# A change to a kernel

A Trainium2 kernel in raw Bass. Each change is traced through the code before it is run; then its result is given, and at the end why.

## The inputs

From the reference program:

~~~python
kernel_name = 'mk_conv_preact_d1_conv_nchw128_13a5b9'
~~~

The reference program's inputs, by name, type and shape:

~~~text
x: float32 [2, 128, 256, 256]
L0_conv_D: float32 [1, 128]
L0_conv_A_re0: float32 [128, 64]
L0_conv_A_im0: float32 [128, 64]
L0_conv_C_re0: float32 [2, 128, 64]
L0_conv_C_im0: float32 [2, 128, 64]
L0_conv_log_dt0: float32 [128]
L0_conv_A_re1: float32 [128, 64]
L0_conv_A_im1: float32 [128, 64]
L0_conv_C_re1: float32 [2, 128, 64]
L0_conv_C_im1: float32 [2, 128, 64]
L0_conv_log_dt1: float32 [128]
~~~

## The kernel

This version passes the check below. Parts that the changes do not touch are left out, as marked.

~~~python
import math
from contextlib import ExitStack
import concourse.bass as bass
from concourse import mybir
ALU = mybir.AluOpType
ACT = mybir.ActivationFunctionType
AX = mybir.AxisListType
F32 = mybir.dt.float32
F16 = mybir.dt.float16
I32 = mybir.dt.int32
P = 128
B, C, L = 2, 128, 256
N = 64
GC = 4
G = C // GC
UNITS = G * B
PAIRS = UNITS * 2
LOW, HIGH = 32, 8
ENT = LOW + HIGH
PART = 16
# ... lines 21 to 32 left out
Z_SCALE = 2.0 ** -15
# ... lines 34 to 37 left out
TWO_PI = 2.0 * math.pi
# ... lines 39 to 43 left out
SPLIT_LEAD = 3
# ... lines 45 to 49 left out
def conv_block(nc, x, D, params, coefs, out):
# ... lines 51 to 54 left out
    with ctx:
        def sb(name, shape, dt=F32, where=ctx):
            return where.enter_context(nc.sbuf_tensor(name, shape, dt))
        def pb(name, shape, where=ctx):
            return where.enter_context(nc.psum_tensor(name, shape, F32))
        def sem(name):
            return ctx.enter_context(nc.semaphore(name))
        x_sb = sb("x_sb", [P, 8, GC, 2 * L])
        W = sb("W", [P, 2, GC * 4, W_COLS], F16)
        d_bc = sb("d_bc", [P, C])
        y_bc = sb("y_bc", [P, C])
        ones = sb("ones", [P, P])
        eps_gn = sb("eps_gn", [P, 1])
        bst = sb("bst", [P, 2, 2, GC, 6])
        st = sb("st", [P, 2, 6])
        negm = sb("negm", [P, 2, 2])
        sq = sb("sq", [P, 2, 2])
# ... lines 72 to 76 left out
        t_coef = sb("t_coef", [P, 4, 2, 2, GC])
        turned = sb("turned", [P, 14, P])
        ident = sb("ident", [P, P])
# ... lines 80 to 83 left out
        ang = sb("ang", [P, 2, ENT * 2 * PART])
        osc = sb("osc", [P, 2, ENT * 2 * PART])
        g_a = sb("g_a", [P, 2, 2 * HIGH * 2 * PART])
        g_b = sb("g_b", [P, 2, 2 * HIGH * 2 * PART])
        krow = sb("krow", [P, 2 * HIGH, LOW])
        v16 = sb("v16", [P, 2, 2 * L], F16)
        l1 = sb("l1", [P, 1])
        rl1 = sb("rl1", [P, 1])
        l1_diag = sb("l1_diag", [P, P])
        y_half = sb("y_half", [P, PART])
        u_sb = sb("u_sb", [P, 4, 4, 2, P])
        xh = sb("xh", [P, 4, 4, 2, P], F16)
        xl = sb("xl", [P, 4, 4, 2, P], F16)
# ... lines 97 to 103 stand in the diff
        dt_pow = sb("dt_pow", [P, 2], where=gen)
        th = sb("th", [P, 2, 2 * N], where=gen)
        tau = sb("tau", [P, 2, 2 * N], where=gen)
        turns = sb("turns", [P, 2, 2 * N], where=gen)
        em = sb("em", [P, 2 * N], where=gen)
        ep = sb("ep", [P, 2 * N], where=gen)
        sin1 = sb("sin1", [P, 2 * N], where=gen)
# ... lines 111 to 131 stand in the diff
        gen_ps = pb("gen_ps", [P, 512])
        s_par = sem("modes_loaded")
        s_c = sem("coefficients_loaded")
        s_dbc = sem("d_broadcast")
        s_const = sem("constants_ready")
        s_dconst = sem("vector_constants_ready")
        s_v = sem("vector_chain")
        s_dt = sem("dt_ready")
        s_xz = sem("xz_ready")
        s_sqr = sem("squares_of_a_ready")
        s_tau = sem("tau_ready")
# ... lines 143 to 152 stand in the diff
        g_ang = sem("angles_ready")
        g_whole = sem("whole_turns_ready")
        g_frac = sem("fractions_ready")
        g_sine = sem("sines_ready")
        g_expo = sem("exponents_ready")
# ... lines 158 to 176 left out
        agg_done = sem("agg_done")
        stat_ps = sem("partition_sums_in_psum")
        negm_done = sem("negm_done")
        dev_done = sem("dev_done")
# ... lines 181 to 195 left out
        def x_pair(n):
            c = 2 * (n % 2)
            return x_sb[:, n // 2 % 8, c:c + 2, :]
# ... lines 199 to 201 left out
            return 2 * gg + 2 if gg < 2 else gg + 4
        def table(buf, c, i):
            return flat(buf, c, i).rearrange("p (e a h) -> p e a h", a=2, h=PART)
        def flat(buf, c, i):
            lo, hi = PIECES[i]
# ... lines 207 to 214 stand in the diff
            lo, hi = PIECES[i]
            rows = slice(2, 4) if i == 0 else slice(0, 2)
            return of_part(rows, c, hi - lo), per_entry(slice(0, HIGH) if i == 0 else slice(lo - HIGH, hi - HIGH))
        def exponent_operands(c, i):
            lo, hi = PIECES[i]
            return of_part(slice(4, 6), c, hi - lo), per_entry(
                slice(LOW, LOW + HIGH) if i == 0 else slice(lo - HIGH, hi - HIGH))
        def factor(c, kind, k):
            r = 6 + 4 * kind + 2 * k
            return of_part(slice(r, r + 2), c, HIGH)
        def g_of(buf, c):
            return buf[:, c % 2, :].rearrange("p (k e a h) -> p k e a h", k=2, e=HIGH, a=2)
        swapped = gen_ps[:, 0:HIGH * 2 * PART].rearrange("p (e a h) -> p e a h", e=HIGH, a=2)
        def timetable(j):
            for c in range(1, PARTS):
                at, r = (SECOND, j) if c == 1 else (LATER, j - THIRD_BEGINS - PART * (c - 2))
# ... lines 231 to 236 left out
        def _(sp):
            sp.dma_start(a_in[:, :], params).then_inc(s_par, 16)
            def load_x(U):
                sp.dma_start(x_sb[:, U % 8], x_v[U % 2, U // 2]).then_inc(x_loaded[U % 8], 16)
            def w_rows(g, first, last):
                return bass.AP(v_dram, (g * GC * 4 + first) * (2 * L),
                               [[2, P], [2 * L, last - first], [1, W_COLS]])
            def load_w(g):
                sp.dma_start(W[:, g % 2, :, :], w_rows(g, 0, GC * 4)).then_inc(w_loaded[g % 2], 16)
            def store_rows(c):
                sp.wait_ge(g_vhi, 2 * c + 2)
                sp.wait_ge(g_vlo, 2 * c + 2)
                for q in range(STRIPS):
                    ch = PART * c + PART // 2 * (q % 2)
                    sp.dma_start(v_dram.ap()[ch:ch + PART // 2, q // 2].rearrange("h l m -> h (l m)"),
                                 v16[32 * q:32 * q + PART // 2, :, :].rearrange("h l m -> h (l m)")).then_inc(g_vout, 16)
            sp.dma_start(c_in[:, :, :, :, :].rearrange("p i c a n -> p (i c a n)"), coefs).then_inc(s_c, 16)
# ... lines 254 to 267 left out
            for U in range(UNITS):
                if U + 8 < UNITS:
                    sp.wait_ge(u_done, 2 * U + 2)
                    sp.wait_ge(t_done, 2 * U + 2)
                    load_x(U + 8)
                if U:
                    sp.wait_ge(y_done, 4 * U)
                    sp.dma_start(out_v[(U - 1) % 2, (U - 1) // 2], t_sb[:, (U - 1) % 4, :, :]
                                 ).then_inc(stored[(U - 1) % 4], 16)
                if U == 6:
                    store_rows(1)
                if U % 8 == 6 and U > 6 and U // 8 + 1 < PARTS:
                    store_rows(U // 8 + 1)
                if U % 2 == 0 and U and U // 2 + 1 < G:
                    sp.wait_ge(s2_done, 4 * U)
                    if U % 8 == 6:
                        sp.wait_ge(g_vout, 16 * STRIPS * (U // 8 + 2))
                    load_w(U // 2 + 1)
            for c in (0, 2):
                sp.wait_ge(y_done, 2 * PAIRS - 2 + c)
# ... lines 288 to 291 left out
        def _(pool):
            pool.memset(ident[:, :], 0.0).then_inc(s_const, 1)
            pool.memset(ones[:, :], 1.0 / P).then_inc(s_const, 1)
# ... lines 295 to 297 left out
            pool.iota(steps[:, LOW:LOW + HIGH], pattern=[[LOW, HIGH]], base=0, channel_multiplier=0,
                      allow_small_or_imprecise_dtypes=True).then_inc(s_const, 1)
            pool.wait_ge(s_const, 5)
            pool.affine_select(out=ident[:, :], in_=ident[:, :], compare_op=ALU.not_equal, fill=1.0,
                               base=0, pattern=[[-1, P]], channel_multiplier=1).then_inc(s_const, 1)
# ... lines 303 to 328 stand in the diff
                m, r = negm[:, q, :], nw[:, q, 6:8]
                d = d_bc[:, GC * gg:GC * gg + GC].unsqueeze(1).to_broadcast([P, 2, GC])
                def wide(col):
                    return col.unsqueeze(2).to_broadcast([P, 2, GC])
                pool.wait_ge(rec_done, gg + 1)
# ... lines 334 to 337 left out
                pool.tensor_scalar(nw[:, q, 4:6], nw[:, q, 2:4], -0.5, 1.5, ALU.mult, ALU.add).then_inc(nw_done, 1)
# ... lines 339 to 343 left out
                pool.wait_ge(nw_done, gg * 6 + 6)
                pool.tensor_tensor(t_coef[:, gg % 4, 1, :, :], t_coef[:, gg % 4, 0, :, :], wide(m), ALU.mult
                                   ).then_inc(coef_done, 1)
                pool.wait_ge(coef_done, gg * 3 + 1)
                pool.tensor_scalar(t_coef[:, gg % 4, 0, :, :], t_coef[:, gg % 4, 0, :, :], 1.0, None, ALU.add
# ... lines 349 to 362 stand in the diff
                    ins = pool.tensor_scalar(t_sb[:, U % 4, c, :], x_sb[:, U % 8, c, :],
                                             t_coef[:, kk, 0, b, c:c + 1], t_coef[:, kk, 1, b, c:c + 1],
                                             ALU.mult, ALU.add)
                ins.then_inc(t_done, 1)
            def angles(c, i):
                pool.wait_ge(g_tab, 3 * c - 3)
                of, by = angle_operands(c, i)
                tt(table(ang, c, i), of, by, ALU.mult).then_inc(g_ang, 1)
            def exponents(c, i):
                pool.wait_ge(g_frac, 3 * c + i + 1)
                of, by = exponent_operands(c, i)
                tt(table(ang, c, i), of, by, ALU.mult).then_inc(g_expo, 1)
            def products(c, i):
                pool.wait_ge(g_mod, 3 * c + i + 1)
                pool.wait_ge(g_sine, 3 * c + i + 1)
                tt(flat(osc, c, i), flat(osc, c, i), flat(ang, c, i), ALU.mult).then_inc(g_tab, 1)
            def part_a(c, k):
                pool.wait_ge(g_tab, 3 * c + 1)
                pool.wait_ge(g_mode, c - 1)
                tt(g_of(g_a, c)[:, k], high(c), factor(c, 0, k), ALU.mult).then_inc(g_ga, 1)
            def part_sum(c, k):
                pool.wait_ge(g_gb, 2 * c + k + 1)
                pool.wait_ge(g_ga, 2 * c + k + 1)
                tt(g_of(g_a, c)[:, k], g_of(g_a, c)[:, k], g_of(g_b, c)[:, k], ALU.add).then_inc(g_sum, 1)
            def tables(j):
                for c, at, r in timetable(j):
# ... lines 389 to 391 left out
                        part_a(c, k)
                    for k in counted(at["sum"], r):
                        part_sum(c, k)
                    for i in counted(at["ang"], r):
                        angles(c, i)
# ... lines 397 to 424 stand in the diff
            act.activation(kw[:, 0, :], a_re, ACT.Square).then_inc(s_sqr, 1)
# ... lines 426 to 443 stand in the diff
                act.wait_ge(g_frac, 3 * c + i + 1)
                act.activation(flat(osc, c, i), flat(osc, c, i), ACT.Sin, bias=phase_2pi[:, 0:1],
                               scale=-TWO_PI).then_inc(g_sine, 1)
            def moduli(c, i):
                act.wait_ge(g_expo, 3 * c + i + 1)
                act.activation(flat(ang, c, i), flat(ang, c, i), ACT.Exp).then_inc(g_mod, 1)
            def root(gg):
                q = gg % 2
                ps = 8 * ((gg + 1) % 2)
                act.wait_ge(stat_ps, dev_count(gg))
                act.activation(ve[:, q, :], st_ps[:, ps + 4:ps + 6], ACT.Identity, bias=eps_gn[:, 0:1]
# ... lines 455 to 457 left out
            def deviation(gg):
                q = gg % 2
                means = st_ps[:, 8 * q:8 * q + 4].rearrange("p (u s) -> p u s", s=2)[:, :, 0]
                act.wait_ge(stat_ps, mean_count(gg))
                act.activation(negm[:, q, :], means, ACT.Copy, scale=-1.0).then_inc(negm_done, 1)
                act.wait_ge(negm_done, gg + 1)
                for u in range(2):
                    act.activation(sq[:, q, u:u + 1], st[:, q, 2 * u:2 * u + 1], ACT.Square,
                                   bias=negm[:, q, u:u + 1]).then_inc(dev_done, 1)
                act.wait_ge(dev_done, gg * 4 + 2)
                for u in range(2):
                    act.activation(st[:, 1 - q, 4 + u:5 + u], sq[:, q, u:u + 1], ACT.Identity,
                                   bias=st[:, q, 2 * u + 1:2 * u + 2]).then_inc(dev_done, 1)
            def split(n):
                if n >= PAIRS:
                    return
                kk, b = n // 4 % 4, n // 2 % 2
                act.wait_ge(coef_done, 3 * (n // 4) + 3)
                if n >= 4:
                    act.wait_ge(xl_done, n - 3)
                act.activation(u_sb[:, n % 4],
                               x_pair(n).rearrange("p c (s q t) -> p (c s) t q", s=2, t=2),
                               ACT.Identity, bias=u_coef[:, kk, 1, b:b + 1], scale=u_coef[:, kk, 0, b:b + 1]
                               ).then_inc(u_done, 1)
                act.wait_ge(u_done, n + 1)
                if n >= 4:
                    act.wait_ge(s1_done, n - 3)
                act.activation(xh[:, n % 4], u_sb[:, n % 4], ACT.Copy).then_inc(xh_done, 1)
            def z_hi(n):
                if n >= PAIRS:
# ... lines 488 to 491 left out
                act.activation(zh[:, n % 2], z_ps[:, n % 2].rearrange("p i (a r t) -> p (i a) t r", a=2, t=2)
                               [:, :, ::-1, ::-1], ACT.Copy, scale=Z_SCALE).then_inc(zh_done, 1)
            def tables(j):
                for c, at, r in timetable(j):
                    for i in counted(at["sine"], r):
# ... lines 497 to 535 stand in the diff
            deviation(1)
            for j in range(PAIRS):
                if j and j % 4 == 0 and j // 4 + 1 < G:
                    root(j // 4 + 1)
                split(j + SPLIT_LEAD)
# ... lines 541 to 543 left out
                if j == 2:
                    deviation(2)
                if j and j % 4 == 0 and j // 4 + 2 < G:
                    deviation(j // 4 + 2)
                tables(j)
        @block.tensor
# ... lines 550 to 560 stand in the diff
                pe.matmul(st_ps[:, 8 * q + 4:8 * q + 6], ones[:, :], st[:, q, 4:6], start=True, stop=True
# ... lines 562 to 568 stand in the diff
            def first_product(n):
                if n >= PAIRS:
                    return
                g = n // 4
# ... lines 573 to 581 left out
                for i in range(2):
                    row = 4 * (2 * (n % 2) + i)
                    for t in range(2):
                        n_mm = 0
                        for s in range(2):
                            for u, half in ((xh, 0), (xh, 1), (xl, 0)):
                                ins = pe.matmul(z_ps[:, n % 2, i, L * t:L * t + L], u[:, n % 4, 2 * i + s, t, :],
                                                W[:, g % 2, row + half, s:s + L], start=n_mm == 0, stop=n_mm == 5)
                                n_mm += 1
                ins.then_inc(s1_done, 1)
            def second_product(n):
# ... lines 593 to 596 left out
                for i in range(2):
                    row = 4 * (2 * (n % 2) + i) + 2
                    if n:
                        pe.wait_ge(y_done, 2 * n - 1 + i)
                    for s in range(2):
                        n_mm = 0
                        for t in range(2):
                            for z, half in ((zh, 0), (zh, 1), (zl, 0)):
                                ins = pe.matmul(y_ps[:, i, L * s:L * s + L], z[:, n % 2, 2 * i + t, s, :],
                                                W[:, w, row + half, t:t + L], start=n_mm == 0, stop=n_mm == 5)
                                n_mm += 1
# ... lines 608 to 614 stand in the diff
                pe.wait_ge(g_ybc, 2 * c)
                pe.matmul(gen_ps[:, 0:HIGH * 2 * PART], swap[:, :], flat(osc, c, 0), start=True, stop=True
                          ).then_inc(g_swap, 1)
            def mode_sums(c):
                half = PART // 2
                low = osc[:, c % 2, HIGH * 2 * PART:].rearrange("p (e a h) -> p e a h", a=2, h=PART)
                pe.wait_ge(g_tab, 3 * c + 3)
                pe.wait_ge(g_sum, 2 * c + 2)
                for h in range(half):
                    for q in range(STRIPS):
                        hh = half * (q % 2) + h
                        ins = pe.matmul(gen_ps[32 * q:32 * q + 32, 2 * HIGH * h:2 * HIGH * h + 2 * HIGH],
                                        low[:, :, q // 2, hh], g_of(g_a, c)[:, :, :, q // 2, hh], start=True, stop=True)
                ins.then_inc(g_mode, 1)
            def y_factor(c):
                pe.wait_ge(g_l1, 4 * c + 4)
                pe.matmul(gen_ps[:, 0:P], ones[:, :], l1_diag[:, :], start=True, stop=True).then_inc(g_yps, 1)
            def tables(j):
                for c, at, r in timetable(j):
                    if r == at["swap"]:
                        exchange(c)
                    if r == at["mode"]:
                        mode_sums(c)
# ... lines 638 to 668 stand in the diff
            for j in range(PAIRS):
                if j and j % 4 == 0 and j // 4 + 1 < G:
                    if j // 4 + 2 < G:
                        both_sums(j // 4 + 2)
                    else:
                        dev_sum(j // 4 + 1)
                first_product(j + 1)
                if j == 0:
                    dev_sum(1)
                tables(j)
                second_product(j)
                if j == 1:
                    mean_sum(2)
        @block.vector
        def _(dve):
            count = [0]
            def chain(ins):
                count[0] += 1
                ins.then_inc(s_v, 1)
                dve.wait_ge(s_v, count[0])
            def sums(n):
                if n >= PAIRS:
                    return
                U, q, u, c = n // 2, n // 4 % 2, n // 2 % 2, 2 * (n % 2)
                if c == 0:
                    dve.wait_ge(x_loaded[U % 8], 16 * (U // 8) + 16)
                for i in range(2):
                    dve.bn_stats(bst[:, q, u, c + i, :], x_sb[:, U % 8, c + i, :]).then_inc(bn_done, 1)
                if c == 2:
                    dve.wait_ge(bn_done, 2 * (n - 4) + 2)
                    dve.bn_aggr(st[:, q, 2 * u:2 * u + 2], bst[:, q, u].rearrange("p c s -> p (c s)")
                                ).then_inc(agg_done, 1)
            def root_reciprocal(gg):
                dve.wait_ge(sd_done, gg + 1)
                dve.reciprocal(r0[:, gg % 2, :], sd[:, gg % 2, :]).then_inc(rec_done, 1)
            def z_lo(n):
# ... lines 705 to 709 left out
                for s in range(2):
                    ins = dve.scalar_tensor_tensor(zl[:, k, :, s, :], z_v[:, :, 1 - s, ::-1], Z_SCALE,
                                                   zh[:, k, :, s, :], ALU.mult, ALU.subtract)
                ins.then_inc(zl_done, 1)
            def results(n):
                U, ch = n // 2, GC * (n // 4) + 2 * (n % 2)
                dve.wait_ge(t_done, n + 1)
                if n % PART == 0:
                    dve.wait_ge(g_ybc, 2 * (n // PART) + 2)
                for i in range(2):
# ... lines 720 to 722 left out
                    dve.scalar_tensor_tensor(t_v, y_v, y_bc[:, ch + i:ch + i + 1], t_v,
                                             ALU.mult, ALU.add).then_inc(y_done, 1)
            def whole_turns(c, i):
                dve.wait_ge(g_ang, 3 * c + i + 1)
                if c:
                    dve.wait_ge(g_mode, c - 1)
                dve.tensor_scalar(flat(osc, c, i), flat(ang, c, i), phase[:, 0:1], MAGIC, ALU.add, ALU.add
                                  ).then_inc(g_whole, 1)
            def fractions(c, i):
                dve.wait_ge(g_whole, 3 * c + i + 1)
                dve.scalar_tensor_tensor(flat(osc, c, i), flat(osc, c, i), MAGIC, flat(ang, c, i),
                                         ALU.subtract, ALU.subtract).then_inc(g_frac, 1)
# ... lines 735 to 737 left out
            def rows_out(c):
# ... lines 739 to 742 left out
                dve.tensor_reduce(l1[:, :], krow[:, :, :], AX.XY, ALU.add, apply_absolute_value=True).then_inc(g_l1, 1)
            forward = krow[:, 0:HIGH, :].rearrange("p m b -> p (m b)")[:, ::-1]
            backward = krow[:, HIGH:, :].rearrange("p m b -> p (m b)")
            def rows_high(c):
# ... lines 747 to 750 left out
                dve.reciprocal(rl1[:, :], l1[:, :]).then_inc(g_l1, 1)
# ... lines 752 to 756 left out
            def rows_low(c):
                for d, k in enumerate((forward, backward)):
                    dve.wait_ge(g_vhi, 2 * c + d + 1)
                    dve.scalar_tensor_tensor(v16[:, 1, L * d:L * d + L], k, rl1[:, 0:1], v16[:, 0, L * d:L * d + L],
                                             ALU.mult, ALU.subtract).then_inc(g_vlo, 1)
                dve.tensor_scalar(l1_diag[:, :], ident[:, :], l1[:, 0:1], None, ALU.mult
                                  ).then_inc(g_l1, 1)
            def y_scales(c):
                both_axes = gen_ps[:, 0:P].rearrange("p (a e h) -> p a e h", a=2, e=2)[:, :, :, 0:PART // 2]
                half = y_half[:, :].rearrange("p (e h) -> p e h", e=2)
# ... lines 767 to 788 left out
            w0, w1, w2 = (wk[:, i, :] for i in range(3))
            dve.memset(phase[0:N, :], 0.25).then_inc(s_dconst, 1)
            dve.memset(phase[N:P, :], 0.0).then_inc(s_dconst, 1)
            dve.memset(phase_2pi[0:N, :], 0.5 * math.pi).then_inc(s_dconst, 1)
            dve.memset(phase_2pi[N:P, :], 0.0).then_inc(s_dconst, 1)
            dve.memset(gen_ps[:, :], 0.0).then_inc(s_dconst, 1)
            def clamp(r, src):
                chain(dve.tensor_scalar(r, src, -87.0, 88.0, ALU.max, ALU.min))
            def exponent(k, r):
                chain(dve.tensor_scalar(k, r, 1.0 / math.log(2.0), MAGIC, ALU.mult, ALU.add))
                chain(dve.tensor_scalar(k, k, MAGIC, None, ALU.subtract))
            def remainder(k, r, part):
                chain(dve.scalar_tensor_tensor(r, k, -part, r, ALU.mult, ALU.add))
            def two_to(power, k):
                chain(dve.tensor_scalar(power.bitcast(I32), k, 127.0, float(2 ** 23), ALU.add, ALU.mult))
            def horner(res, r, f):
                if f == 5040.0:
                    ins = dve.tensor_scalar(res, r, 1.0 / f, None, ALU.mult)
                else:
                    ins = dve.scalar_tensor_tensor(res, res, 1.0 / f, r, ALU.add, ALU.mult)
                count[0] += 1
                ins.then_inc(s_v, 1)
            def horner_ready():
                dve.wait_ge(s_v, count[0])
            dve.wait_ge(s_par, 16)
            dk, dr = wk[:, 0, 0:2], wk[:, 1, 0:2]
            clamp(dr, ldt)
            exponent(dk, dr)
            remainder(dk, dr, LN2_HI)
            remainder(dk, dr, LN2_LO)
            two_to(dt_pow[:, :], dk)
            for f in (5040.0, 720.0, 120.0, 24.0, 6.0, 2.0, 1.0):
                horner(dt[:, :], dr, f)
                horner_ready()
            dve.scalar_tensor_tensor(dt[:, :], dt[:, :], 1.0, dt_pow[:, :], ALU.add, ALU.mult).then_inc(s_dt, 1)
            dve.wait_ge(s_dt, 1)
            for a in range(2):
                cols = slice(a * N, a * N + N)
                dve.tensor_scalar(th[:, 0, cols], a_im[:, cols], dt[:, a:a + 1], None, ALU.mult)
                ins = dve.tensor_scalar(th[:, 1, cols], a_im[:, cols], dt[:, a:a + 1], float(LOW), ALU.mult, ALU.mult)
            chain(ins)
            chain(dve.tensor_scalar(turns[:, :, :], th[:, :, :], 1.0 / TWO_PI, MAGIC, ALU.mult, ALU.add))
            chain(dve.tensor_scalar(turns[:, :, :], turns[:, :, :], MAGIC, None, ALU.subtract))
            chain(dve.scalar_tensor_tensor(tau[:, :, :], turns[:, :, :], -TP1, th[:, :, :], ALU.mult, ALU.add))
# ... lines 833 to 840 stand in the diff
            def exponents(i):
# ... lines 842 to 908 stand in the diff
            part_b(0, 0)
            part_b(0, 1)
            for k in range(2):
                dve.wait_ge(g_gb, k + 1)
                dve.tensor_tensor(g_of(g_a, 0)[:, k], g_of(g_a, 0)[:, k], g_of(g_b, 0)[:, k], ALU.add).then_inc(g_sum, 1)
            rows_out(0)
            root_reciprocal(0)
# ... lines 916 to 920 left out
            for i in range(3):
                whole_turns(1, i)
            for i in range(3):
                fractions(1, i)
# ... lines 925 to 927 left out
            for j in range(PAIRS):
# ... lines 929 to 961 left out
~~~

## The check

Each version is built for the chip and then run in the instruction-level simulator with its race detector on. The run must end, and the outputs must be finite and agree with the reference within bounds. A version can fail by a data race, a semaphore race, a deadlock, NaN or inf, wrong values, a read of memory that it has not written, or a refusal by the build. The simulator fills memory that was never written with NaN and refuses most reads of bytes that still belong to an earlier tile.

## Change 1, to the kernel above

~~~diff
--- before.py
+++ after.py
@@ -97,7 +97,7 @@
         zh = sb("zh", [P, 2, 4, 2, P], F16)
         zl = sb("zl", [P, 2, 4, 2, P], F16)
         gen = ExitStack()
-        srcs = sb("srcs", [P, 14, N], where=gen)
+        srcs = sb("srcs", [P, 14, 2, N], where=gen)
         a_in = sb("a_in", [P, 4 * N + 2], where=gen)
         c_in = sb("c_in", [P, 2, 2, 2, N], where=gen)
         dt = sb("dt", [P, 2], where=gen)
@@ -111,21 +111,22 @@
         sinh = sb("sinh", [P, 2 * N], where=gen)
         sinh2 = sb("sinh2", [P, 2 * N], where=gen)
         wk = sb("wk", [P, 3, 2 * N], where=gen)
-        kw = sb("kw", [P, 6, 2 * N], where=gen)
-        kc = sb("kc", [P, 6, 2, 2 * N], where=gen)
+        kw = sb("kw", [P, 12, 2 * N], where=gen)
+        kc = sb("kc", [P, 4, 2, 2 * N], where=gen)
+        xz = sb("xz", [P, 2 * N], where=gen)
+        tau_in = sb("tau_in", [P, 2 * N], where=gen)
         gen.close()
         t_sb = sb("t_sb", [P, 4, GC, 2 * L])
         a_re = a_in[:, 0:2 * N]
         a_im = a_in[:, 2 * N:4 * N]
         ldt = a_in[:, 4 * N:4 * N + 2]
-        xz = srcs[:, 4:6, :].rearrange("p a n -> p (a n)")
         genp = ExitStack()
-        p_turn = pb("p_turn", [N, 2, 512], where=genp)
-        p_kturn = pb("p_kturn", [N, 2, 512], where=genp)
+        p_turn = pb("p_turn", [P, 2, 512], where=genp)
+        p_kturn = pb("p_kturn", [P, 2, 512], where=genp)
         genp.close()
         z_ps = pb("z_ps", [P, 2, 2, 512])
         genq = ExitStack()
-        p_first = pb("p_first", [N, 14, PART], where=genq)
+        p_first = pb("p_first", [P, 2, 512], where=genq)
         genq.close()
         y_ps = pb("y_ps", [P, 2, 512])
         st_ps = pb("st_ps", [P, 512])
@@ -143,10 +144,10 @@
         s_k = sem("pool_mode_chain")
         s_sin = sem("mode_sines_ready")
         s_ksrc = sem("k_sources_ready")
+        s_kdup = sem("k_sources_doubled")
         s_turn = sem("turned_in_psum")
         s_turned = sem("turned_in_sbuf")
         s_first = sem("first_turned_in_psum")
-        s_firsted = sem("first_turned_in_sbuf")
         s_kturn = sem("k_turned_in_psum")
         s_kturned = sem("k_turned_in_sbuf")
         s_as = sem("scalar_statistics_chain")
@@ -207,8 +208,12 @@
             return buf[:, c % 2, lo * 2 * PART:hi * 2 * PART]
         def high(c):
             return table(osc, c, 0)
+        def first_rows(rows):
+            bank, r = (0, rows.start) if rows.start < 6 else (1, rows.start - 6)
+            return p_first[:, bank, PART * r:PART * r + 2 * PART].rearrange("p (a h) -> p a h", a=2)
         def of_part(rows, c, e):
-            return turned[:, rows, PART * c:PART * c + PART].unsqueeze(1).to_broadcast([P, e, 2, PART])
+            of = turned[:, rows, PART * c:PART * c + PART] if c else first_rows(rows)
+            return of.unsqueeze(1).to_broadcast([P, e, 2, PART])
         def per_entry(cols):
             return steps[:, cols].unsqueeze(2).unsqueeze(3).to_broadcast([P, cols.stop - cols.start, 2, PART])
         def angle_operands(c, i):
@@ -303,26 +308,10 @@
             pool.wait_ge(s_const, 6)
             pool.tensor_copy(swap[:, 0:N], ident[:, N:P]).then_inc(s_const, 1)
             pool.tensor_copy(swap[:, N:P], ident[:, 0:N]).then_inc(s_const, 1)
-            count = [0]
-            def after(*instructions):
-                for ins in instructions:
-                    ins.then_inc(s_k, 1)
-                count[0] += len(instructions)
-                pool.wait_ge(s_k, count[0])
             def tt(out, a, b, op):
                 return pool.tensor_tensor(out, a, b, op)
-            k = [kw[:, i, :] for i in range(6)]
-            c_re = c_in[:, 0].rearrange("p c a n -> p c (a n)")
-            c_im = c_in[:, 1].rearrange("p c a n -> p c (a n)")
-            def both(row):
-                return row.unsqueeze(1).to_broadcast([P, 2, 2 * N])
             pool.wait_ge(s_sqr, 2)
-            after(tt(k[2], k[0], k[1], ALU.add))
-            pool.wait_ge(s_tau, 1)
-            pool.wait_ge(s_c, 16)
-            after(tt(kc[:, 0], c_re, both(a_re), ALU.mult), tt(kc[:, 1], c_im, both(a_im), ALU.mult),
-                  tt(kc[:, 2], c_re, both(a_im), ALU.mult), tt(kc[:, 3], c_im, both(a_re), ALU.mult))
-            after(tt(kc[:, 4], kc[:, 0], kc[:, 1], ALU.add), tt(kc[:, 5], kc[:, 2], kc[:, 3], ALU.subtract))
+            pool.tensor_tensor(kw[:, 2, :], kw[:, 0, :], kw[:, 1, :], ALU.add).then_inc(s_k, 1)
             pool.wait_ge(s_dbc, 16)
             def newton(gg):
                 q = gg % 2
@@ -349,14 +338,17 @@
                                    ).then_inc(coef_done, 1)
                 pool.tensor_scalar(u_coef[:, gg % 4, :, :], nw[:, q, 6:10].rearrange("p (c u) -> p c u", c=2),
                                    U_SCALE, None, ALU.mult).then_inc(coef_done, 1)
-            def split(n):
+            def low(n):
                 if n >= PAIRS:
                     return
-                U, kk, b = n // 2, n // 4 % 4, n // 2 % 2
                 pool.wait_ge(xh_done, n + 1)
                 if n >= 4:
                     pool.wait_ge(s1_done, n - 3)
                 pool.tensor_tensor(xl[:, n % 4], u_sb[:, n % 4], xh[:, n % 4], ALU.subtract).then_inc(xl_done, 1)
+            def residual(n):
+                if n >= PAIRS:
+                    return
+                U, kk, b = n // 2, n // 4 % 4, n // 2 % 2
                 if U >= 4:
                     pool.wait_ge(stored[U % 4], 16 * (U // 4))
                 for c in (2 * (n % 2), 2 * (n % 2) + 1):
@@ -397,28 +389,34 @@
                     for i in counted(at["expo"], r):
                         exponents(c, i)
             newton(0)
-            pool.wait_ge(s_turned, 4)
+            pool.wait_ge(s_turned, 2)
             for i in range(3):
                 angles(1, i)
+            low(0)
+            low(1)
             pool.wait_ge(s_kturn, 1)
-            for n in range(3):
-                split(n)
+            residual(0)
+            low(2)
+            residual(1)
+            residual(2)
             newton(1)
             for j in range(PAIRS):
                 if j and j % 4 == 0 and j // 4 + 1 < G:
                     newton(j // 4 + 1)
-                split(j + SPLIT_LEAD)
+                low(j + SPLIT_LEAD)
+                residual(j + SPLIT_LEAD)
                 tables(j)
         @block.scalar
         def _(act):
             junk = u_sb[:, 0:2].rearrange("p k c t q -> p (k c t q)")
             def unit_mean(U):
                 act.wait_ge(x_loaded[U], 16)
-                act.wait_ge(s_as, 2 * U)
-                act.activation(junk, x_sb[:, U].rearrange("p c w -> p (c w)"), ACT.Copy, scale=-1.0 / (GC * 2 * L),
-                               accum_out=negm[:, 0, U:U + 1]).then_inc(s_as, 1)
+                if U:
+                    act.wait_ge(s_as, U)
+                act.activation(junk, x_sb[:, U].rearrange("p c w -> p (c w)"), ACT.Copy, scale=1.0 / (GC * 2 * L),
+                               accum_out=st[:, 0, 2 * U:2 * U + 1]).then_inc(s_as, 1)
             def unit_squares(U):
-                act.wait_ge(s_as, 2 * U + 1)
+                act.wait_ge(s_as, U + 2)
                 act.activation(junk, x_sb[:, U].rearrange("p c w -> p (c w)"), ACT.Square,
                                bias=negm[:, 0, U:U + 1], accum_out=sq[:, 0, U:U + 1]).then_inc(s_as, 1)
             act.wait_ge(s_par, 16)
@@ -426,18 +424,17 @@
             act.activation(kw[:, 1, :], a_im, ACT.Square).then_inc(s_sqr, 1)
             act.wait_ge(s_dt, 1)
             for a in range(2):
-                act.activation(srcs[:, 4 + a, :], a_re[:, a * N:a * N + N], ACT.Copy, scale=dt[:, a:a + 1]
+                act.activation(xz[:, a * N:a * N + N], a_re[:, a * N:a * N + N], ACT.Copy, scale=dt[:, a:a + 1]
                                ).then_inc(s_xz, 1)
+            for half in range(2):
+                for a in range(2):
+                    act.activation(srcs[:, 4 + a, half, :], a_re[:, a * N:a * N + N], ACT.Copy, scale=dt[:, a:a + 1]
+                                   ).then_inc(s_xz, 1)
             unit_mean(0)
-            act.wait_ge(s_first, 1)
-            for half in range(2):
-                act.activation(turned[N * half:N * half + N, 0:6, 0:PART], p_first[:, 0:6, :], ACT.Copy
-                               ).then_inc(s_firsted, 1)
+            unit_mean(1)
             act.wait_ge(s_tau, 1)
-            act.activation(sin1[:, :], srcs[:, 0:2, :].rearrange("p a n -> p (a n)"), ACT.Sin, scale=TWO_PI
-                           ).then_inc(s_sin, 1)
-            act.activation(sinh[:, :], srcs[:, 0:2, :].rearrange("p a n -> p (a n)"), ACT.Sin, scale=math.pi
-                           ).then_inc(s_sin, 1)
+            act.activation(sin1[:, :], tau_in[:, :], ACT.Sin, scale=TWO_PI).then_inc(s_sin, 1)
+            act.activation(sinh[:, :], tau_in[:, :], ACT.Sin, scale=math.pi).then_inc(s_sin, 1)
             act.wait_ge(s_sin, 2)
             act.activation(sinh2[:, :], sinh[:, :], ACT.Square).then_inc(s_sin, 1)
             def sines(c, i):
@@ -497,39 +494,37 @@
                         sines(c, i)
                     for i in counted(at["mod"], r):
                         moduli(c, i)
-            def turned_rows(rows, cols, src, done):
-                for half in range(2):
-                    act.activation(turned[N * half:N * half + N, rows, cols], src, ACT.Copy,
-                                   scale=-1.0 if half and rows.start == 6 else 1.0).then_inc(done, 1)
+            def turned_rows(first, last, src, done):
+                act.activation(turned[:, first:last, PART:P], src[:, 0:(last - first) * P].rearrange(
+                    "p (r h) -> p r h", h=P)[:, :, PART:P], ACT.Copy).then_inc(done, 1)
+            def doubled(kind):
+                act.wait_ge(s_ksrc, kind + 1)
+                rows = slice(6 + 4 * kind, 10 + 4 * kind)
+                act.activation(srcs[:, rows, 1, :], srcs[:, rows, 0, :], ACT.Copy, scale=1.0 if kind else -1.0
+                               ).then_inc(s_kdup, 1)
+            act.wait_ge(stat_ps, 1)
+            act.activation(negm[:, 0, :], st_ps[:, 0:4].rearrange("p (u s) -> p u s", s=2)[:, :, 0], ACT.Copy,
+                           scale=-1.0).then_inc(negm_done, 1)
+            act.wait_ge(negm_done, 1)
+            unit_squares(0)
             act.wait_ge(s_dconst, 4)
             for i in range(3):
                 sines(0, i)
-            unit_squares(0)
             for i in range(3):
                 moduli(0, i)
-            unit_mean(1)
             unit_squares(1)
             act.wait_ge(s_as, 4)
-            act.activation(st[:, 0, 0:4].rearrange("p (u s) -> p u s", s=2)[:, :, 0], negm[:, 0, :], ACT.Copy,
-                           scale=-1.0).then_inc(agg_done, 1)
-            act.activation(st[:, 0, 0:4].rearrange("p (u s) -> p u s", s=2)[:, :, 1], sq[:, 0, :], ACT.Copy,
-                           scale=1.0 / (GC * 2 * L)).then_inc(agg_done, 1)
-            act.wait_ge(s_first, 2)
+            act.activation(st[:, 1, 4:6], sq[:, 0, :], ACT.Copy, scale=1.0 / (GC * 2 * L)).then_inc(dev_done, 4)
             for kind in range(2):
-                rows = slice(6 + 4 * kind, 10 + 4 * kind)
-                turned_rows(rows, slice(0, PART), p_first[:, rows, :], s_firsted)
-            deviation(0)
+                doubled(kind)
             root(0)
             act.wait_ge(s_turn, 1)
-            turned_rows(slice(0, 4), slice(PART, P), p_turn[:, 0, :].rearrange("p (r h) -> p r h", h=P)[:, :, PART:P],
-                        s_turned)
-            turned_rows(slice(4, 6), slice(PART, P), p_turn[:, 1, 0:256].rearrange("p (r h) -> p r h", h=P)[:, :, PART:P],
-                        s_turned)
-            split(0)
+            turned_rows(0, 4, p_turn[:, 0], s_turned)
+            turned_rows(4, 6, p_turn[:, 1], s_turned)
             act.wait_ge(s_kturn, 1)
             for kind in range(2):
-                turned_rows(slice(6 + 4 * kind, 10 + 4 * kind), slice(PART, P),
-                            p_kturn[:, kind, :].rearrange("p (r h) -> p r h", h=P)[:, :, PART:P], s_kturned)
+                turned_rows(6 + 4 * kind, 10 + 4 * kind, p_kturn[:, kind], s_kturned)
+            split(0)
             split(1)
             z_hi(0)
             split(2)
@@ -550,11 +545,14 @@
         def _(pe):
             def mean_sum(gg):
                 q = gg % 2
-                pe.wait_ge(agg_done, gg * 2 + 2)
                 if gg:
+                    pe.wait_ge(agg_done, gg * 2)
                     pe.wait_ge(ve_done, gg)
-                pe.matmul(st_ps[:, 8 * q:8 * q + 4], ones[:, :], st[:, q, 0:4], start=True, stop=True
-                          ).then_inc(stat_ps, 1)
+                else:
+                    pe.wait_ge(s_as, 2)
+                out, src = (t.rearrange("p (u s) -> p u s", s=2)[:, :, 0:2 if gg else 1]
+                            for t in (st_ps[:, 8 * q:8 * q + 4], st[:, q, 0:4]))
+                pe.matmul(out, ones[:, :], src, start=True, stop=True).then_inc(stat_ps, 1)
             def dev_sum(gg):
                 q = (gg + 1) % 2
                 pe.wait_ge(dev_done, gg * 4 + 4)
@@ -562,7 +560,7 @@
                           ).then_inc(stat_ps, 1)
             def both_sums(gg):
                 q = gg % 2
-                pe.wait_ge(agg_done, gg * 2 + 2)
+                pe.wait_ge(agg_done, gg * 2)
                 pe.wait_ge(dev_done, gg * 4)
                 pe.matmul(st_ps[:, 8 * q:8 * q + 6], ones[:, :], st[:, q, :], start=True, stop=True
                           ).then_inc(stat_ps, 1)
@@ -608,7 +606,7 @@
                     ins.then_inc(s2_done, 1)
             def keep_clock_up(n):
                 for _ in range(n):
-                    pe.matmul(y_ps[:, 1, :], ident[:, :], turned[:, 0:4, :].rearrange("p r h -> p (r h)"),
+                    pe.matmul(y_ps[:, 1, 0:2 * P], ident[:, :], turned[:, 0:2, :].rearrange("p r h -> p (r h)"),
                               start=True, stop=True)
             def exchange(c):
                 pe.wait_ge(g_tab, 3 * c + 1)
@@ -638,31 +636,36 @@
                     if r == at["y"]:
                         y_factor(c)
             def turn_first(r):
-                return pe.transpose(p_first[:, r, :], srcs[0:PART, r, :], ident[0:PART, 0:PART])
+                bank, k = (0, r) if r < 6 else (1, r - 6)
+                return pe.transpose(p_first[:, bank, PART * k:PART * k + PART],
+                                    srcs[0:PART, r].rearrange("p d n -> p (d n)"), ident[0:PART, 0:PART])
             def turn(dst, r):
-                return pe.transpose(dst, srcs[:, r, :], ident[:, :])
+                return pe.transpose(dst, srcs[:, r].rearrange("p d n -> p (d n)"), ident[:, :])
             pe.wait_ge(s_const, 8)
-            pe.wait_ge(s_xz, 2)
-            pe.wait_ge(s_tau, 1)
-            for r in range(6):
+            pe.wait_ge(s_tau, 2)
+            for r in range(4):
+                turn_first(r)
+            pe.wait_ge(s_xz, 6)
+            for r in range(4, 6):
                 ins = turn_first(r)
             ins.then_inc(s_first, 1)
             for r in range(6):
                 ins = turn(p_turn[:, r // 4, 128 * (r % 4):128 * (r % 4) + 128], r)
             ins.then_inc(s_turn, 1)
+            mean_sum(0)
+            exchange(0)
+            dev_sum(0)
             pe.wait_ge(s_ksrc, 2)
+            pe.wait_ge(s_kdup, 2)
             for r in range(6, 14):
                 ins = turn_first(r)
             ins.then_inc(s_first, 1)
-            exchange(0)
-            mean_sum(0)
-            dev_sum(0)
             mode_sums(0)
             for r in range(8):
                 ins = turn(p_kturn[:, r // 4, 128 * (r % 4):128 * (r % 4) + 128], 6 + r)
             ins.then_inc(s_kturn, 1)
             y_factor(0)
-            pe.wait_ge(s_turned, 4)
+            pe.wait_ge(s_turned, 2)
             keep_clock_up(3)
             first_product(0)
             mean_sum(1)
@@ -833,8 +836,9 @@
             chain(dve.scalar_tensor_tensor(tau[:, :, :], turns[:, :, :], -TP2, tau[:, :, :], ALU.mult, ALU.add))
             chain(dve.scalar_tensor_tensor(tau[:, :, :], turns[:, :, :], -TP3, tau[:, :, :], ALU.mult, ALU.add))
             chain(dve.tensor_scalar(tau[:, :, :], tau[:, :, :], 1.0 / TWO_PI, -0.5, ALU.mult, ALU.max))
-            dve.tensor_scalar(srcs[:, 0:4, :].rearrange("p r n -> p (r n)"), tau[:, :, :].rearrange("p l n -> p (l n)"),
-                              0.5, None, ALU.min).then_inc(s_tau, 1)
+            halves = tau[:, :, :].rearrange("p l (a n) -> p (l a) n", a=2).unsqueeze(2).to_broadcast([P, 4, 2, N])
+            dve.tensor_scalar(srcs[:, 0:4], halves, 0.5, None, ALU.min).then_inc(s_tau, 1)
+            dve.tensor_scalar(tau_in[:, :], tau[:, 0, :], 0.5, None, ALU.min).then_inc(s_tau, 1)
             def angles(i):
                 of, by = angle_operands(0, i)
                 dve.tensor_tensor(table(ang, 0, i), of, by, ALU.mult).then_inc(g_ang, 1)
@@ -842,67 +846,75 @@
                 of, by = exponent_operands(0, i)
                 dve.wait_ge(g_frac, i + 1)
                 dve.tensor_tensor(table(ang, 0, i), of, by, ALU.mult).then_inc(g_expo, 1)
-            rden = kw[:, 2, :]
-            dve.wait_ge(s_xz, 2)
-            clamp(w1, xz)
-            exponent(w0, w1)
-            dve.wait_ge(s_firsted, 2)
+            rden = kw[:, 3, :]
+            b_re, b_im, e_re, e_im = (kw[:, i, :] for i in range(4, 8))
+            f_re, f_im, p0, p1 = (kw[:, i, :] for i in range(8, 12))
+            dve.wait_ge(s_k, 1)
+            chain(dve.reciprocal(rden, kw[:, 2, :]))
+            dve.wait_ge(s_first, 1)
             dve.wait_ge(s_const, 5)
             dve.wait_ge(s_dconst, 2)
             angles(0)
             angles(1)
+            angles(2)
+            whole_turns(0, 0)
+            dve.wait_ge(s_xz, 2)
+            clamp(w1, xz[:, :])
+            whole_turns(0, 1)
+            fractions(0, 0)
+            exponent(w0, w1)
+            whole_turns(0, 2)
+            fractions(0, 1)
             remainder(w0, w1, LN2_HI)
-            whole_turns(0, 0)
-            angles(2)
+            fractions(0, 2)
             remainder(w0, w1, LN2_LO)
-            fractions(0, 0)
-            whole_turns(0, 1)
+            exponents(0)
             horner(em[:, :], w1, 5040.0)
-            whole_turns(0, 2)
+            dve.scalar_tensor_tensor(b_re, a_re, 2.0, rden, ALU.mult, ALU.mult)
             horner_ready()
             horner(em[:, :], w1, 720.0)
-            fractions(0, 1)
+            exponents(1)
             horner_ready()
             horner(em[:, :], w1, 120.0)
-            fractions(0, 2)
-            horner_ready()
+            chain(dve.scalar_tensor_tensor(b_im, a_im, 2.0, rden, ALU.mult, ALU.mult))
             horner(em[:, :], w1, 24.0)
-            exponents(0)
+            exponents(2)
             horner_ready()
             horner(em[:, :], w1, 6.0)
-            exponents(1)
             horner_ready()
             horner(em[:, :], w1, 2.0)
-            exponents(2)
+            two_to(w2, w0)
+            horner(em[:, :], w1, 1.0)
             horner_ready()
-            horner(em[:, :], w1, 1.0)
-            two_to(w2, w0)
             chain(dve.tensor_tensor(em[:, :], em[:, :], w2, ALU.mult))
-            dve.wait_ge(s_k, 1)
-            dve.reciprocal(rden, rden)
             dve.tensor_tensor(ep[:, :], em[:, :], w2, ALU.add)
             chain(dve.scalar_tensor_tensor(em[:, :], w2, -1.0, em[:, :], ALU.add, ALU.add))
-            k4, k5 = kw[:, 4, :], kw[:, 5, :]
             def both(row):
                 return row.unsqueeze(1).to_broadcast([P, 2, 2 * N])
             dve.wait_ge(s_sin, 3)
-            dve.scalar_tensor_tensor(k4, sinh2[:, :], -2.0, ep[:, :], ALU.mult, ALU.mult)
-            chain(dve.tensor_tensor(k5, ep[:, :], sin1[:, :], ALU.mult))
-            dve.tensor_tensor(k4, k4, em[:, :], ALU.add)
-            chain(dve.scalar_tensor_tensor(k5, k5, 2.0, rden, ALU.mult, ALU.mult))
-            dve.wait_ge(s_k, 7)
-            chain(dve.scalar_tensor_tensor(k4, k4, 2.0, rden, ALU.mult, ALU.mult))
-            dve.tensor_tensor(kc[:, 1], kc[:, 5], both(k5), ALU.mult)
-            dve.tensor_tensor(kc[:, 3], kc[:, 4], both(k5), ALU.mult)
-            dve.tensor_tensor(kc[:, 0], kc[:, 4], both(k4), ALU.mult)
-            chain(dve.tensor_tensor(kc[:, 2], kc[:, 5], both(k4), ALU.mult))
+            dve.scalar_tensor_tensor(e_re, sinh2[:, :], -2.0, ep[:, :], ALU.mult, ALU.mult)
+            chain(dve.tensor_tensor(e_im, ep[:, :], sin1[:, :], ALU.mult))
+            dve.tensor_tensor(p1, e_im, b_im, ALU.mult)
+            chain(dve.tensor_tensor(e_re, e_re, em[:, :], ALU.add))
+            dve.tensor_tensor(p0, e_re, b_re, ALU.mult)
+            dve.tensor_tensor(f_im, e_im, b_re, ALU.mult)
+            chain(dve.tensor_tensor(w0, e_re, b_im, ALU.mult))
+            dve.tensor_tensor(f_re, p0, p1, ALU.add)
+            chain(dve.tensor_tensor(f_im, f_im, w0, ALU.subtract))
+            dve.wait_ge(s_c, 16)
+            c_re = c_in[:, 0].rearrange("p c a n -> p c (a n)")
+            c_im = c_in[:, 1].rearrange("p c a n -> p c (a n)")
+            dve.tensor_tensor(kc[:, 0], c_re, both(f_re), ALU.mult)
+            chain(dve.tensor_tensor(kc[:, 1], c_im, both(f_im), ALU.mult))
+            dve.tensor_tensor(kc[:, 2], c_re, both(f_im), ALU.mult)
             part = [kc[:, i].rearrange("p c (a n) -> p (c a) n", a=2) for i in range(4)]
-            dve.tensor_tensor(srcs[:, 6:10, :], part[0], part[1], ALU.add).then_inc(s_ksrc, 1)
-            dve.tensor_tensor(srcs[:, 10:14, :], part[2], part[3], ALU.subtract).then_inc(s_ksrc, 1)
+            dve.tensor_tensor(srcs[:, 6:10, 0, :], part[0], part[1], ALU.subtract).then_inc(s_ksrc, 1)
+            chain(dve.tensor_tensor(kc[:, 3], c_im, both(f_re), ALU.mult))
+            dve.tensor_tensor(srcs[:, 10:14, 0, :], part[2], part[3], ALU.add).then_inc(s_ksrc, 1)
             for i in range(3):
                 dve.wait_ge(g_mod, i + 1)
                 dve.tensor_tensor(flat(osc, 0, i), flat(osc, 0, i), flat(ang, 0, i), ALU.mult).then_inc(g_tab, 1)
-            dve.wait_ge(s_firsted, 6)
+            dve.wait_ge(s_first, 2)
             dve.wait_ge(g_tab, 1)
             for k in range(2):
                 dve.tensor_tensor(g_of(g_a, 0)[:, k], high(0), factor(0, 0, k), ALU.mult).then_inc(g_ga, 1)
~~~

### Trace

1. Hunks in order.
 - `srcs` becomes [P, 14, 2, N]. `kw` has 12 rows and `kc` 4; `xz` and `tau_in` are new buffers. `p_turn` and `p_kturn` have P partitions, and `p_first` is [P, 2, 512].
 - `s_kdup` is added and `s_firsted` removed.
 - `of_part` reads `p_first` for c = 0.
 - Pool loses the k chain and keeps one add. Its `split` becomes `low` and `residual`.
 - Scalar: the means go to `st` directly, the `xz` copies are split, `turned_rows` writes only PART:P, and `doubled` is added.
 - PE: `mean_sum` has new waits and columns, `both_sums` has a new count, `keep_clock_up` reads rows 0:2, and the transposes are 128 wide and reordered.
 - Vector: `halves`, `tau_in`, and a reordered mode chain using `kw` rows 3 to 11.

2. PSUM layout. `z_ps` takes 4 banks, `y_ps` 2, `st_ps` 1 and `gen_ps` 1, eight in all. `p_turn` and `p_kturn` (2 + 2) lie under `z_ps`, and `p_first` (2) under `y_ps`. `first_rows` puts rows 0 to 5 in bank 0 (96 columns) and rows 6 to 13 in bank 1 (128 columns), each within 512.

3. Does PE write a `p_first` bank while Vector reads it? `turn_first(0..5)` fill bank 0, then `s_first` = 1, and Vector waits for 1 before `angles(0)`. `turn_first(6..13)` write bank 1, and Vector reads bank 0 in `exponents`, which is a different bank. Vector waits `s_first` 2 before `factor(0, ...)`. The Trainium skill's PSUM page says collisions go by bank × quadrant, so this split holds.

4. Does `y_ps` get overwritten too soon? `keep_clock_up` writes `y_ps[:, 1]` after `y_factor(0)`, which waits `g_l1` ≥ 4. Those increments come from the `rows_*` code after the `part_b` reads, so the bank is free by then.

5. `s_as`: `unit_mean(0)` gives 1, and `unit_mean(1)` waits 1 and gives 2. `mean_sum(0)` waits 2. `unit_squares(0)` waits 2 and gives 3; `unit_squares(1)` waits 3 and gives 4. The wait for 4 is met. `st[:, 0, 0]` and `st[:, 0, 2]` are written, and `mean_sum(0)` reads only s = 0, so the unwritten columns 1 and 3 are not touched. `negm` reads `st_ps` columns 0 and 2.

6. `dev_done`: one increment of 4 follows the write of `st[:, 1, 4:6]`. `dev_sum(0)` has q = 1 and waits 4. `deviation(1)` waits `dev_done` 6 = 4 + 2 and `negm_done` 2 = 1 + 1. `agg_done` no longer counts group 0; group 1 needs 2 and `mean_sum(1)` waits 2. Group 2 needs 4, which fits as well.

7. Is there a cycle? PE runs `mean_sum(0)`, then `exchange(0)` (needs `g_tab` 1), then `dev_sum(0)`, then waits `s_kdup` 2. Scalar needs `stat_ps` 1, runs sines and moduli, squares and `doubled`, and none of that needs `exchange(0)`. Vector issues `g_tab` after both `s_ksrc` increments without waiting on PE beyond `s_first` 1. No cycle appears.

8. Pool: `pool.wait_ge(s_turned, 2)` matches the two `turned_rows` increments. `low(0)` waits `xh_done` 1, which Scalar's `split(0)` gives after `s_kturn`. That requires PE's `s_kturn`, which needs nothing from `low`. `residual(0)` writes `t_sb`, which lies over the closed generator buffers, only after `s_kturn`. By then the transposes of `srcs` are complete, and the chained Vector reads of `kc` and `c_in` precede `s_ksrc`.

9. Doubling: `doubled(0)` writes `srcs[:, 6:10, 1]` scaled by -1 and `doubled(1)` writes `srcs[:, 10:14, 1]`. PE waits `s_ksrc` 2 and `s_kdup` 2. Rows 0 to 3 come whole from `halves` (`s_tau`), and rows 4 and 5 from four copies; `s_xz` reaches 6 = 2 + 4.

10. Mode algebra: f = e · conj(a) · 2/|a|². f_re = e_re·b_re + e_im·b_im and f_im = e_im·b_re − e_re·b_im, as written. The real part of c·f is c_re·f_re − c_im·f_im and the imaginary part is c_re·f_im + c_im·f_re. Both match. In the `horner` interleave each wait covers the latest count.

11. Two PSUM inputs on one Vector instruction? `factor(0, ...)` is now in PSUM. The `g_ga` product uses `high(0)` in `osc` (SBUF) and is legal. `part_b` is left out. If it multiplies `swapped` (in `gen_ps`) by a factor, both inputs would be PSUM, and the Trainium skill's PSUM page allows one. The body is unseen, so this remains a risk and not the finding.

12. Who writes `turned[:, :, 0:PART]` now? The removed lines wrote `turned[N * half:N * half + N, 0:6, 0:PART]` and, through `slice(0, PART)`, rows 6 to 13. The new `turned_rows` writes `turned[:, first:last, PART:P]` only. No added line writes columns 0 to 15, and the printed part shows no memset of `turned`.

13. Who reads those columns? `of_part` for c ≥ 1 starts at column 16 or later, and for c = 0 it reads PSUM. But `keep_clock_up` reads `turned[:, 0:2, :].rearrange("p r h -> p (r h)")`, that is 256 columns: 0:16 and 128:144 are row 0 and row 1's first 16. The call `keep_clock_up(3)` follows `pe.wait_ge(s_turned, 2)`, which covers only columns 16:128 of each row. `turned` is allocated in `ctx`, outside the `gen` stack, so no closed buffer filled those bytes beforehand. These bytes are NaN fill at the first such matmul.

14. Would the result be harmless? The product lands in `y_ps[:, 1, 0:256]`, and `second_product` later overwrites it with `start=True`, so the outputs need not carry it. The read of unwritten SBUF still happens on every schedule, and the check names that as a failure.

15. Weighing: counts, banks and ordering close. The certain fault is the PE read of `turned` columns 0 to 15, before any real convolution work. The forecast is a read of never-written memory in `keep_clock_up`; a build refusal over `part_b` is the second possibility.

Verdict before the run: it reads memory that it has not written, or goes out of bounds (chance of passing: 10 in 100).

### Result

The version was refused by the build.

~~~text
AssertionError: tensor_tensor: in0 and in1 cannot both be in PSUM; an instruction reads at most one non-scalar input from PSUM (copy one to SBUF first)
  line 971, in kernel: conv_block(nc, x, d.rearrange("o h -> (o h)"), params, coefs, out)
  line 685, in conv_block: @block.vector
  line 921, in _: part_b(0, 0)
  line 740, in part_b: dve.tensor_tensor(g_of(g_b, c)[:, k], swapped, factor(c, 1, k), ALU.mult).then_inc(g_gb, 1)
~~~

## Trying a fix

Step 11 names this as a risk: line 740's `in0` is `swapped` in `gen_ps`, `in1` is `factor(0, 1, k)` in `p_first`, from the new `of_part`. Only rows 10 to 13 need SBUF. Behind it: step 13's unwritten columns, `tau_in` read at `s_tau` 1, `s_kturned` totalling 2, not 4.

~~~diff
--- before.py
+++ after.py
@@ -213,5 +213,6 @@
             return p_first[:, bank, PART * r:PART * r + 2 * PART].rearrange("p (a h) -> p a h", a=2)
         def of_part(rows, c, e):
-            of = turned[:, rows, PART * c:PART * c + PART] if c else first_rows(rows)
+            in_sbuf = c or rows.start >= 10
+            of = turned[:, rows, PART * c:PART * c + PART] if in_sbuf else first_rows(rows)
             return of.unsqueeze(1).to_broadcast([P, e, 2, PART])
         def per_entry(cols):
@@ -433,5 +434,5 @@
             unit_mean(0)
             unit_mean(1)
-            act.wait_ge(s_tau, 1)
+            act.wait_ge(s_tau, 2)
             act.activation(sin1[:, :], tau_in[:, :], ACT.Sin, scale=TWO_PI).then_inc(s_sin, 1)
             act.activation(sinh[:, :], tau_in[:, :], ACT.Sin, scale=math.pi).then_inc(s_sin, 1)
@@ -497,5 +498,5 @@
             def turned_rows(first, last, src, done):
                 act.activation(turned[:, first:last, PART:P], src[:, 0:(last - first) * P].rearrange(
-                    "p (r h) -> p r h", h=P)[:, :, PART:P], ACT.Copy).then_inc(done, 1)
+                    "p (r h) -> p r h", h=P)[:, :, PART:P], ACT.Copy).then_inc(done, 2 if first >= 6 else 1)
             def doubled(kind):
                 act.wait_ge(s_ksrc, kind + 1)
@@ -607,5 +608,5 @@
             def keep_clock_up(n):
                 for _ in range(n):
-                    pe.matmul(y_ps[:, 1, 0:2 * P], ident[:, :], turned[:, 0:2, :].rearrange("p r h -> p (r h)"),
+                    pe.matmul(y_ps[:, 1, 0:2 * (P - PART)], ident[:, :], turned[:, 0:2, PART:P],
                               start=True, stop=True)
             def exchange(c):
@@ -916,4 +917,6 @@
                 dve.tensor_tensor(flat(osc, 0, i), flat(osc, 0, i), flat(ang, 0, i), ALU.mult).then_inc(g_tab, 1)
             dve.wait_ge(s_first, 2)
+            chain(dve.tensor_copy(turned[:, 10:14, 0:PART],
+                                  p_first[:, 1, 4 * PART:8 * PART].rearrange("p (r h) -> p r h", h=PART)))
             dve.wait_ge(g_tab, 1)
             for k in range(2):
~~~

The copy puts rows 10 to 13 in `turned`, and `chain` orders it before `part_b`, so each product has one PSUM input. `keep_clock_up` now reads only written columns, Scalar waits for `tau_in`, and `s_kturned` again reaches 2 and 4, which unprinted waits likely expect. The copy adds one `s_v` count, which `chain` tracks. A hidden fault in left-out counts or in the new schedule remains the main risk. Chance of passing: 77 in 100.

The patched version gave wrong values.

~~~text
output 0 (2, 128, 256, 256): relative error 1.113e+00 (under 2e-2 is asked for); farthest at (0, 99, 113, 145): -18.226442337036133 for 14.191108703613281
~~~

### A second try, on top of the first

The refusal is gone, and a fault that it hid shows: output 0 has relative error 1.113, far over 2e-2. Step 10 checked c·f but not the sign that rows 10 to 13 carry. Before the change `kc[:, 5]` was c_re·a_im − c_im·a_re, minus the imaginary part of c·conj(a), so `srcs[:, 10:14]` held minus the imaginary part. The halves kept their signs: rows 6 to 9 turn negative in the second half, rows 10 to 13 in neither. The new `part[2]` + `part[3]` is plus the imaginary part, so every `factor(c, 1, k)` is negated. A repair must restore that sign in both halves. Negating f_im at its source does so with three operators: `part[0]` + `part[1]` keeps the real part, and `part[2]` − `part[3]` gives the negated imaginary one.

~~~diff
--- before.py
+++ after.py
@@ -902,5 +902,5 @@
             chain(dve.tensor_tensor(w0, e_re, b_im, ALU.mult))
             dve.tensor_tensor(f_re, p0, p1, ALU.add)
-            chain(dve.tensor_tensor(f_im, f_im, w0, ALU.subtract))
+            chain(dve.tensor_tensor(f_im, w0, f_im, ALU.subtract))
             dve.wait_ge(s_c, 16)
             c_re = c_in[:, 0].rearrange("p c a n -> p c (a n)")
@@ -910,7 +910,7 @@
             dve.tensor_tensor(kc[:, 2], c_re, both(f_im), ALU.mult)
             part = [kc[:, i].rearrange("p c (a n) -> p (c a) n", a=2) for i in range(4)]
-            dve.tensor_tensor(srcs[:, 6:10, 0, :], part[0], part[1], ALU.subtract).then_inc(s_ksrc, 1)
+            dve.tensor_tensor(srcs[:, 6:10, 0, :], part[0], part[1], ALU.add).then_inc(s_ksrc, 1)
             chain(dve.tensor_tensor(kc[:, 3], c_im, both(f_re), ALU.mult))
-            dve.tensor_tensor(srcs[:, 10:14, 0, :], part[2], part[3], ALU.add).then_inc(s_ksrc, 1)
+            dve.tensor_tensor(srcs[:, 10:14, 0, :], part[2], part[3], ALU.subtract).then_inc(s_ksrc, 1)
             for i in range(3):
                 dve.wait_ge(g_mod, i + 1)
~~~

The three operators restore the old signs of rows 6 to 13, and the doubling signs already match the removed copies. No wait, count or buffer changes, and the last run ended with finite values and no race, so scheduling should hold. The group-0 statistics, the exponential and the row order agree with the old arithmetic when recounted. What remains is a second wrong value in left-out lines, which seems unlikely. Chance of passing: 93 in 100.

The patched version passed the check.

The last run confirms the patched version under the check; it was not run on a chip. It cures the refusal and the wrong values. It gives up the direct PSUM read for rows 10 to 13, at one chained Vector copy. The `s_tau`, `s_kturned` and `keep_clock_up` hunks were not tested alone, and the `s_kturned` one guesses at left-out waits. "three operators" is false: two operators change, and the `f_im` line swaps its operands.

## Why change 1 failed

The Trainium skill's PSUM page lets a VectorE instruction take at most one tensor input from PSUM. Before the change, `of_part` always returned `turned` in SBUF, which kept `part_b` within that rule.

The second rule is one of meaning: a rewritten formula must leave in `srcs` the values, signs included, that its readers were written for. The removed products with `kc[:, 4]` and `kc[:, 5]` did that.

On a chip. The build refuses this version, so no program exists and nothing reaches a chip.

The trace in hindsight. Step 11 named this pair and the one-PSUM-input rule, then set it aside as "a risk and not the finding". The printed code made it much stronger. `swapped` has the shape of one `g_b` half, `exchange` fills those columns, and `part_a` pairs `high(c)` with kind 0, which leaves kind 1 for `swapped`. A build refusal also comes before any memory read, so step 15 ranked the two in the wrong order.

The read in `keep_clock_up` of columns 0 to 15 of `turned[:, 0:2, :]`, found in step 13, fits the printed code, but no run showed it. The patched version reads `PART:P`.

Step 10's algebra is right as mathematics, but its "Both match" does not show that the values are kept. It compared the products with textbook algebra rather than with the replaced code. The run after the first try gave wrong values, and the run after the sign was restored passed.

Step 15's claim that counts and ordering close is also false, and no step compared the order of the `tau_in` write with its readers. Vector writes `srcs[:, 0:4]` with the first `s_tau` increment and `tau_in` with the second, while Scalar read `tau_in` for `sin1` and `sinh` after `act.wait_ge(s_tau, 1)` only. By the printed code that read was not ordered behind the write. The patched version waits for 2; no run tested that fault alone. No step counted `s_kturned` either: its total falls from 4 to 2, and the printed code shows no wait on it.

To carry over. When a helper that supplies operands switches from SBUF to PSUM, list every Vector instruction that takes its result and check where the other tensor input lies, before ranking any fault that only a run could meet. When a mode formula is rewritten, compare its signs with the code it replaces.
